# A change to a kernel

A Trainium2 kernel in Tile. Each change is traced through the code before it is run; then its result is given, and at the end why.

## The inputs

From the reference program:

~~~python
kernel_name = 'mk_conv_seq_d1_conv_nchw512_10f044'
def setup_inputs(seed: int = 0):
    np.random.seed(seed)
    _w = jnp.asarray
    def _rec_inputs():
        import jax
        import jax.numpy as jnp
        _gk = jax.random.key(seed)
        x = 7.22e-05 + 1 * jax.random.normal(jax.random.fold_in(_gk, 1), (16, 512, 32, 32), jnp.float32)
        return x
    x = _rec_inputs()
    def _L0_conv_setup():
        import jax, jax.numpy as jnp
        import numpy as np
        NUM_HEADS = 4
        NUM_GROUPS = 8
        EPS = 1e-05
        key = jax.random.key(seed)
        ks = jax.random.split(key, 4)
        b, c, h, w = (16, 512, 32, 32)
        x = jax.random.normal(ks[0], (b, c, h, w), dtype=jnp.float32)
        norm_gamma = jnp.ones((c,), dtype=jnp.float32)
        norm_beta = jnp.zeros((c,), dtype=jnp.float32)
        qkv_w = jax.random.normal(ks[1], (3 * c, c), dtype=jnp.float32) * c ** (-0.5)
        qkv_b = jnp.zeros((3 * c,), dtype=jnp.float32)
        proj_w = jax.random.normal(ks[2], (c, c), dtype=jnp.float32) * c ** (-0.5)
        proj_b = jnp.zeros((c,), dtype=jnp.float32)
        return {'x': x, 'norm_gamma': norm_gamma, 'norm_beta': norm_beta, 'qkv_w': qkv_w, 'qkv_b': qkv_b, 'proj_w': proj_w, 'proj_b': proj_b}
    _L0_conv_all = _L0_conv_setup()
    _L0_conv_in = {k: v for k, v in _L0_conv_all.items() if k in ('norm_gamma', 'norm_beta', 'qkv_w', 'qkv_b', 'proj_w', 'proj_b', )}
    del _L0_conv_all
    return {
        "x": x,
        "L0_conv_norm_gamma": _L0_conv_in["norm_gamma"],
        "L0_conv_norm_beta": _L0_conv_in["norm_beta"],
        "L0_conv_qkv_w": _L0_conv_in["qkv_w"],
        "L0_conv_qkv_b": _L0_conv_in["qkv_b"],
        "L0_conv_proj_w": _L0_conv_in["proj_w"],
        "L0_conv_proj_b": _L0_conv_in["proj_b"],
    }
~~~

## The kernel

This version passes the check below. Parts that the changes do not touch are left out, as marked.

~~~python
import math
from contextlib import ExitStack, nullcontext
import concourse.bass as bass
import concourse.tile as tile
from concourse import mybir
from concourse.bass import ds, ts
from concourse.masks import make_identity
from concourse._compat import with_exitstack
F32 = mybir.dt.float32
I32 = mybir.dt.int32
AF = mybir.ActivationFunctionType
ALU = mybir.AluOpType
AX = mybir.AxisListType
P = 128
HEADS = 4
GROUPS = 8
EPS = 1e-5
BLK = 32
HALF = 512
LIMIT = 1e20
URGENT = 40
class Norm:
    def __init__(self, nc, gn, ps, avg, neghalf, gamma, beta, ncc, n, tags=("acc", "acc")):
# ... lines 24 to 26 left out
        self.pin = lambda ins: ins
    def chunk(self, mv, x, c):
        for step in self.chunk_steps(mv, x, c):
            step()
# ... lines 31 to 38 left out
    def group(self, mv, first=0):
        for step in self.group_steps(mv, first):
            step()
        return self.result
    def group_steps(self, mv, first=0, sign=1.0):
# ... lines 44 to 52 left out
        def scale():
            ins = nc.vector.tensor_mul(tile_("sc"), t["rstd"], self.gamma[:, first : first + k])
            self.result = t["mu"], t["sc"]
            return ins
        return [
            lambda: nc.tensor.matmul(bank("pm"), self.avg, mv[:, :, 0], start=True, stop=True),
            lambda: nc.vector.tensor_sub(tile_("d"), mv[:, :, 0], t["pm"]),
            lambda: nc.vector.tensor_mul(tile_("d2"), t["d"], t["d"]),
            lambda: nc.vector.tensor_add(tile_("vv"), t["d2"], mv[:, :, 1]),
            lambda: nc.vector.tensor_scalar_mul(tile_("mu"), t["pm"], sign),
            lambda: nc.tensor.matmul(bank("pv"), self.avg, t["vv"], start=True, stop=True),
            lambda: nc.vector.tensor_scalar_add(tile_("ve"), t["pv"], EPS),
            lambda: nc.gpsimd.tensor_tensor(
                tile_("rstd"), t["ve"], self.neghalf[:, :k], ALU.pow
            ),
            scale,
        ]
    def shift(self, mu, sc, first=0):
        nc, k = self.nc, mu.shape[1]
        t = self.gn.tile([P, k], F32, tag="t", name="t")
        self.pin(nc.vector.tensor_mul(t, mu, sc))
        sh = self.gn.tile([P, k], F32, tag="sh", name="sh")
        self.pin(nc.vector.tensor_sub(sh, self.beta[:, first : first + k], t))
        return sh
    def apply(self, xn, x, sc, sh, c, on_scalar):
        i = slice(c, c + 1)
        if on_scalar:
            return self.nc.scalar.activation(
                xn, x, AF.Identity, bias=sh[:, i], scale=sc[:, i]
            )
        return self.nc.vector.tensor_scalar(xn, x, sc[:, i], sh[:, i], ALU.mult, ALU.add)
# ... lines 84 to 96 left out
):
    nc = tc.nc
    B, C, N = x.shape
    NCC = C // P
    NH2 = N // HALF
    NB = N // P
    GC = C // GROUPS
    SCALE = 1.0 / math.sqrt(C // HEADS)
    assert C // HEADS == P and P % GC == 0 and GC % 32 == 0 and NCC == 4 and NH2 == 2
    dims = (B, C, N, NCC, NH2, NB, GC, SCALE)
# ... lines 107 to 133 left out
KC = 2
# ... lines 135 to 184 left out
def fast_path(ctx, tc, x, sources, out, consts, flag, dims):
    nc = tc.nc
    B, C, N, NCC, NH2, NB, GC, SCALE = dims
# ... lines 188 to 201 left out
    lpool = ctx.enter_context(tc.tile_pool(name="l", bufs=1))
    upool = ctx.enter_context(tc.tile_pool(name="u", bufs=2))
    ypool = ctx.enter_context(tc.tile_pool(name="y", bufs=2))
    gn = ctx.enter_context(tc.tile_pool(name="gn", bufs=2))
    dpool = ctx.enter_context(tc.tile_pool(name="rows", bufs=4, space=DRAM))
    kept = ctx.enter_context(tc.tile_pool(name="kept", bufs=1, space=DRAM))
    ps_s = ctx.enter_context(tc.tile_pool(name="ps_s", bufs=2, space=PSUM))
    ps_o = ctx.enter_context(tc.tile_pool(name="ps_o", bufs=1, space=PSUM))
    ps_a = ctx.enter_context(tc.tile_pool(name="ps_a", bufs=2, space=PSUM))
    opening_banks = ExitStack()
    banks = {"first": opening_banks.enter_context(
        tc.tile_pool(name="ps_y", bufs=2, space=PSUM)
    )}
    def other_banks():
        opening_banks.close()
        banks["own"] = ctx.enter_context(tc.tile_pool(name="ps_z", bufs=1, space=PSUM))
    spans = one.tile([BLK, B * HEADS], F32, name="spans")
    ones = one.tile([BLK, 1], F32, name="ones")
    table = one.tile([P, 2, BLK], F32, name="table")
    xs, xb, vs, qs, ks, os_, ob = {}, {}, {}, {}, {}, {}, {}
    mvs, scaled, xw, qw = {}, {}, {}, {}
    old = min(OLD, B)
    every_x = xpool.tile([P, NCC * N], F32, tag="x", name="x")
    def load_x(b, chunks=range(NCC)):
        for c in chunks:
# ... lines 227 to 235 stand in the diff
    home = {
        h: tpool.tile([P, 4, HALF], F32, tag=f"home{h}", name=f"home_{h}") for h in "AB"
    }
    load_x(0)
    primer = one.tile([BLK, 1], F32, name="primer")
    nc.gpsimd.memset(ones, 1.0)
    nc.scalar.activation(primer, ones, AF.Exp)
    nc.vector.memset(avg, 0.0)
    for g in range(P // GC):
        nc.vector.memset(avg[ts(g, GC), ts(g, GC)], 1.0 / GC)
    nc.vector.memset(neghalf, -0.5)
    eps = one.tile([P, 1], F32, name="eps")
    nc.vector.memset(eps, EPS)
    nc.gpsimd.memset(table, 0.0)
    for t, src in ((gamma_sb, gamma), (beta_sb, beta)):
        nc.gpsimd.dma_start(t, src)
    norm = Norm(nc, gn, ps_o, avg, neghalf, gamma_sb, beta_sb, NCC, N, ("o0", "o1"))
    def stats_steps(b, c):
        mean, spread_ = table[:, 0, c : c + 1], table[:, 1, c : c + 1]
        t = {}
        def first():
# ... lines 257 to 266 left out
            nc.scalar.activation(t["junk"], xs[b, c], AF.Identity, accum_out=sums[:, 0:1])
            nc.scalar.mul(mean, sums[:, 0:1], 1.0 / N)
            nc.scalar.mul(sums[:, 1:2], sums[:, 0:1], -1.0 / N)
        def second():
            sums = t["sums"]
            nc.scalar.activation(
                t["junk"], xs[b, c], AF.Square, bias=sums[:, 1:2], accum_out=spread_
            )
        return first, second
    def stats_chunk(b, c):
        run(stats_steps(b, c))
    def stats_group(b):
# ... lines 279 to 282 left out
        def gather():
            t["all"] = lpool.tile([P, N], F32, tag="tt", name=f"groups_{b}")
            rows = t["all"][:, : 6 * BLK].rearrange("p (s j) -> p s j", s=3)
            both = t["both"] = t["all"][:, 6 * BLK : 6 * BLK + 2]
            ve = t["all"][:, 6 * BLK + 2 : 6 * BLK + 3]
# ... lines 288 to 291 left out
            v.bn_aggr(both, rows.rearrange("p s j -> p j s"))
            v.tensor_scalar_add(ve, both[:, 1:2], EPS)
            nc.gpsimd.tensor_tensor(both[:, 1:2], ve, neghalf[:, 0:1], ALU.pow)
        def scale():
            back = t["all"][:, 8 * BLK : 10 * BLK].rearrange("p (s j) -> p s j", s=2)
            v.transpose(back, t["both"].unsqueeze(2).to_broadcast([P, 2, BLK]))
            sc = gn.tile([P, NCC], F32, tag="sc", name="sc")
            v.tensor_mul(sc, back[:, 1, k], gamma_sb)
            sh = norm.shift(back[:, 0, k], sc)
            for c in range(NCC):
                scaled[b, c] = sc, sh, c
        def part(n, step):
            with tc.issue_after(added[b - 1, 1, n].ins), tc.high_priority(2 * URGENT):
                step()
        first, second = (2, 3) if b == 1 else (3, 4) if b <= old else (2, 2)
        return [lambda: part(first, gather), lambda: part(second, scale)]
    def normalise(b, c, half, on_scalar=True):
        t = xs[b, c][:, ts(half, HALF)]
        sc, sh, i = scaled[b, c]
        return norm.apply(t, t, sc, sh, i, on_scalar)
# ... lines 312 to 359 left out
        to = dst.rearrange("p (r k) d -> p r k d", k=KC)
# ... lines 361 to 435 left out
    def keep_factors(site, groups, t, sums, eng):
# ... lines 437 to 443 left out
        for g, have in groups:
# ... lines 445 to 447 left out
            for c in range(2):
                eng.dma_start(store[site, g, c][:, o, 0:2, :], t[:, i, :, c, :])
            eng.dma_start(store[site, g, 0][:, o, 2, :], s1[:, i])
            eng.dma_start(store[site, g, 0][:, o, 3, :], s2[:, i])
            eng.dma_start(store[site, g, 1][:, o, 2, :], s4[:, i])
    wv, beside, between = {}, {}, {}
    def stage_v():
# ... lines 455 to 463 left out
        for n in ("a11", "a21", "a22", "a12"):
            r, kk = int(n[1]) - 1, int(n[2]) - 1
            for k in range(KC):
                nc.sync.dma_start(
                    wv[n][:, k, :], qkv_wT[ts(KC * kk + k, P), ds(base + r * HC, HC)]
                )
    def keep_kept(site, part, eng):
        if site == "v":
            t = rpool.tile([P, 4, HALF], F32, tag=f"r{part}", name=f"kv_tt_{part}")
            tt = t[:, :2].rearrange("p s (f d) -> p s f d", d=P)
            beside["s4"] = t[:, 2].rearrange("p (f d) -> p f d", d=P)
        else:
            tt = lpool.tile([P, 2, 4, P], F32, tag="tt", name=f"kproj_tt_{part}")
        if part == 0 and site == "proj":
            beside["s4"] = beside["spare"].rearrange("p (f d) -> p f d", d=P)
        if part == 0:
            keep_factors(
                site, ((0, (0, 1)), (1, (0, 1))),
                beside["v"].rearrange("p f (k c d) -> p f k c d", k=KC, c=2),
                (tt[:, 0], tt[:, 1], beside["s4"]), eng,
            )
            return
        for i, (n, g, o) in enumerate((("s3", 2, 0), ("a22", 2, 1), ("s4", 3, 0))):
            one = slice(i, i + 1)
            keep_factors(
                site, ((g, (o,)),),
                wv[n].rearrange("p k (c d) -> p k c d", c=2).unsqueeze(1),
                (tt[:, 0, one], tt[:, 1, one], beside["s4"][:, one]), eng,
# ... lines 492 to 501 left out
    def run(units):
        for u in units:
            u()
    def strassen(name, mm, out_, width=HALF, upper_first=False, copy=None, seeded=False):
# ... lines 506 to 514 left out
        def kept_copy(n):
# ... lines 516 to 518 left out
            with tc.high_priority(URGENT):
# ... lines 520 to 522 left out
        def p1():
# ... lines 524 to 529 left out
            with tc.high_priority(URGENT):
# ... lines 531 to 556 left out
        units = {1: p1, 2: p2, 3: p3, 4: p4, 5: p5, 6: p6, 7: p7}
        return [units[i] for i in ((1, 5, 2, 6, 7, 4, 3) if upper_first else ORDER)]
    results_of = {}
    shift = {"now": 0, "next": 0}
    def two_levels(name, site, b, blocks, finish, sums="make", homes="BBBB", prepare=None):
# ... lines 562 to 564 left out
        def placed():
            return tc.high_priority(URGENT) if opening else nullcontext()
        def part(g, i, row=None):
# ... lines 568 to 590 left out
        def make_sum(g, m):
# ... lines 592 to 597 left out
            with ExitStack() as order:
                if sums == "keep" and g == 0 and m in ("t1", "t2"):
                    order.enter_context(tc.issue_after(added[b - 1, 1, NB - 1].ins))
                    order.enter_context(tc.high_priority(URGENT))
# ... lines 602 to 613 left out
        def group_units(g):
# ... lines 615 to 629 left out
            def mm(acc, j, first):
# ... lines 631 to 633 left out
                with tc.issue_after(latest["product"].ins) if last else nullcontext():
                    for i in range(n):
                        latest["product"] = nc.tensor.matmul(
# ... lines 637 to 639 left out
            def out_(which, a, c=None):
# ... lines 641 to 648 left out
                else:
                    if g == 0:
                        turns = b < old and (b > 0 or site not in range(PAIRS))
                        turns = turns and (site != "proj" or b + 1 < old)
                        shift["now"] = shift["next"] if turns else 0
                        shift["next"] = (shift["next"] + turns) % 3
                    R[g] = rpool.tile(
                        [P, 2, 2, HALF], F32, tag=f"r{(g - shift['now']) % 3}",
# ... lines 657 to 663 left out
                with (
                    tc.high_priority(2 * URGENT if first else URGENT),
# ... lines 666 to 671 left out
            def empty(dst, src, row):
# ... lines 673 to 679 left out
                for i, f in enumerate(group):
# ... lines 681 to 684 left out
                    nc.scalar.activation(
                        dst[:, i, :], src[:, i, :], AF.Identity,
                        bias=projb_sb[:, o : o + 1],
# ... lines 688 to 692 left out
            def unit(*steps):
                def one():
                    for f in steps:
# ... lines 696 to 701 left out
            def end():
                combine(g)
                if g == len(OUTER) - 1:
                    with placed():
                        run(pending)
# ... lines 707 to 732 left out
        def add(o, i, j, row=None):
            def one():
                latest["added"] = nc.vector.tensor_add(
                    part(*o, row), part(*i, row), part(*j, row)
                )
            pending.append(one)
        def done(which, i, j):
            if prepare:
                pending.append(lambda: finish(which, part(*i), None))
                pending.append(lambda: finish(which, None, part(*j)))
                return
            pending.extend(
                lambda r=r: finish(which, r, part(*i, r), part(*j, r)) for r in range(2)
            )
        def combine(g):
            if g == 1 and opening:
                pending.append(lambda: result("c11", 0))
                add((1, 1), (0, 0), (1, 1), 0)
                add((1, 0), (1, 1), (0, 1), 0)
                def lower():
                    with tc.issue_after(latest["outer"].ins):
                        result("c11", 1)
                        nc.vector.tensor_add(part(1, 1, 1), part(0, 0, 1), part(1, 1, 1))
                pending.extend((lambda: None, lower))
            elif g == 1:
                if site == "v":
                    add((1, 1), (0, 0), (1, 1))
                done("c11", (0, 0), (1, 0))
                if site != "v":
                    add((1, 1), (0, 0), (1, 1))
                add((1, 0), (1, 1), (0, 1))
            elif g == 2 and opening:
                add((2, 0), (1, 1), (2, 0), 0)
            elif g == 2:
                add((2, 0), (1, 1), (2, 0))
                done("c22", (2, 0), (0, 1))
                done("c21", (2, 0), (2, 1))
                if prepare:
                    pending.append(lambda: finish("c12", part(1, 0), None))
            elif g == 3 and opening:
                def rest():
                    result("c12", 0)
                    beside["scores"] = latest["result"]
                    with tc.issue_after(latest["result"].ins):
                        for o, i, j in (((1, 0), (1, 1), (0, 1)), ((2, 0), (1, 1), (2, 0))):
                            nc.vector.tensor_add(part(*o, 1), part(*i, 1), part(*j, 1))
# ... lines 779 to 786 left out
            elif g == 3 and prepare:
                pending.append(lambda: finish("c12", None, part(3, 0)))
# ... lines 789 to 793 left out
        def result(which, r):
# ... lines 795 to 798 left out
            latest["result"] = finish(which, r, part(*i, r), part(*j, r))
# ... lines 800 to 812 left out
    def qk_groups(b, pair):
        def finish(which, r, a, c):
# ... lines 815 to 818 left out
            return nc.vector.scalar_tensor_tensor(
                st[b, h][:, ts(half, HALF)], a, qkb_sb[:, i : i + 1], c, ALU.add, ALU.add
# ... lines 821 to 826 left out
    def v_units(b, jj):
        def mm(acc, i, first):
            wi, bn = wv[FACTORS[i][0]], FACTORS[i][1]
            for k in range(KC):
                for g in range(2):
# ... lines 832 to 838 left out
                    run(between.pop((jj, i, 2 * k + g), ()))
# ... lines 840 to 852 left out
    def v_groups(b):
        rows = {}
        def finish(which, h, a, c):
            pair, half = int(which[1]) - 1, int(which[2]) - 1
            if h == 0:
                rows["to"] = ypool.tile(
                    [P, KC, HALF], F32, tag="y", name=f"vt_{b}_{pair}_{half}"
                )
            t = c if which == "c22" else a
            i = 2 * pair + h
            nc.vector.scalar_tensor_tensor(t, a, vb_sb[:, i : i + 1], c, ALU.add, ALU.add)
# ... lines 864 to 867 left out
        to = u.rearrange("p (q i j) -> p j q i", q=n, i=BLK)
# ... lines 869 to 878 left out
    def read_v(b, pair, half, rows):
        n = P // BLK
        if (b, pair) not in vs:
            vs[b, pair] = vpool.tile(
                [P, NH2, 2, P, NB // NH2], F32, tag="v", name=f"v_{b}_{pair}"
# ... lines 884 to 891 left out
    def wide_x(b, r, n):
        return xw[b][:, ts(r, KC * N)].rearrange("p (k n) -> p k n", k=KC)[
            :, :, ds(S3[n], W3)
        ]
    def thirds(b):
# ... lines 897 to 904 left out
        def parts(G):
# ... lines 906 to 908 left out
        def block(G, i, r, ch):
            f = THIRDS[G % count][i]
            if f in RAW_B:
                return xw[b][:, ds(raw_at(f, r, ch), H3)]
# ... lines 913 to 916 left out
        def all_blocks(G, r, ch):
            group = THIRDS[G % count]
            if group[0] in RAW_B:
# ... lines 920 to 923 left out
                return xw[b][:, ds(begin, 2 * d)].rearrange(
                    "p (i q) -> p i q", q=d
                )[:, :, ds(first_ - begin, H3)]
            return forms[G][:, r, : size(G), ts(ch, H3)]
        def make_forms(G):
            p, g = parts(G)
# ... lines 930 to 935 left out
            for i, (f, op, a, c) in enumerate(FORMS_B[g]):
                made[f] = forms[G][:, :, i, :]
                eng = nc.vector
                (eng.tensor_add if op == "+" else eng.tensor_sub)(made[f], of(a), of(c))
# ... lines 940 to 947 left out
        def make_sum(G, m):
            p, g = parts(G)
# ... lines 950 to 961 left out
            with ExitStack() as order:
                if G == 0 and m in ("t1", "t2"):
                    order.enter_context(tc.issue_after(added[b - 1, 1, NB - 1].ins))
                    order.enter_context(tc.high_priority(URGENT))
# ... lines 966 to 979 left out
        def load_weights(G, t):
            p, g = parts(G)
# ... lines 982 to 987 left out
        def sum_weights(G):
            p, g = parts(G)
            if raw(G):
                w = [wts[G, t] for t in range(2)]
                with tc.issue_after(late["third"].ins), tc.high_priority(URGENT):
                    inner_weights(w, size(G), ("s1",))
        def more_weights(G):
            if raw(G):
                w = [wts[G, t] for t in range(2)]
                with tc.high_priority(URGENT):
                    behind(added[max(added)], lambda: inner_weights(w, size(G), ("s3",)))
        def keep_weights(G, t):
            p, g = parts(G)
            if raw(G) and not (first and G in SECOND):
                nc.sync.dma_start(store3[p, g, t], wts[G, t][:, : size(G)])
        def evict(dst, src, row, G):
            p, g = parts(G)
# ... lines 1005 to 1012 left out
            for i, f in enumerate(group):
# ... lines 1014 to 1016 left out
                nc.scalar.activation(
                    dst[:, i, :], src[:, i, :], AF.Identity, bias=column(BIASED[f], p, row)
# ... lines 1019 to 1032 left out
        def group_units(G):
# ... lines 1034 to 1043 left out
                    latest["product"] = nc.tensor.matmul(
                        acc[:, ts(i, H3)], wts[G, t][:, i, slot, :], moving,
                        start=(start and i == 0), stop=True, skip_group_check=True,
                    )
            def out_(which, a, c=None):
# ... lines 1049 to 1056 left out
                step = slots[-1] - slots[0] if n > 1 else 1
# ... lines 1058 to 1099 left out
            def unit(k):
                def one():
# ... lines 1102 to 1107 left out
                    if waiting and late["heads"]:
                        run(waiting)
# ... lines 1110 to 1115 left out
        def turn_part(p, h, part):
            half, q = divmod(part, 2)
# ... lines 1118 to 1123 left out
            to = u[:, h].rearrange("p (q i j) -> p j q i", q=n, i=BLK)[:, ds(2 * q, 2)]
            of = made["vt"][:, h, ts(part, Q)].rearrange("p (j q i) -> p j q i", q=n, i=BLK)
# ... lines 1126 to 1139 left out
        def combine(G):
            p, g = parts(G)
# ... lines 1142 to 1144 left out
            def op(add, o, i, j, frees=()):
                def one():
                    a, c = at(i), at(j)
                    (nc.vector.tensor_add if add else nc.vector.tensor_sub)(at(o), a, c)
                    free(*frees)
                pending.append((G, one))
            def final(m, n, add, i, j, frees=()):
                def qk():
                    head_tiles(b, p)
                    dst = qw[b, p][m // 2][:, :, ds(S3[n], W3)]
                    (nc.vector.tensor_add if add else nc.vector.tensor_sub)(dst, at(i), at(j))
# ... lines 1156 to 1161 left out
                def v():
                    if "vt" not in made:
                        made["vt"] = vpool.tile([P, KC, N], F32, tag="v", name=f"vt_{b}")
                    (nc.vector.tensor_add if add else nc.vector.tensor_sub)(
                        made["vt"][:, :, ds(S3[n], W3)], at(i), at(j)
# ... lines 1167 to 1169 left out
            def alone(m, n, i, scale):
                def one():
                    head_tiles(b, p)
                    for row in range(2):
                        dst = qw[b, p][m // 2][:, row, ds(S3[n], W3)]
                        nc.scalar.activation(
                            dst, at(i, row), AF.Identity,
                            bias=column("k-v" if m else "q+v", p, row), scale=scale,
# ... lines 1178 to 1184 left out
            def turn(*parts_):
                for h in range(2):
                    for part in parts_:
                        pending.append((G, lambda h=h, part=part: turn_part(p, h, part)))
# ... lines 1189 to 1258 left out
    def form_steps(p, c):
        made = {}
        def load():
            for m, base in enumerate((0, 2 * C, C)):
                nc.sync.dma_start(
                    builder["tiles"][m // 2][:, ds(2 * (m % 2), 2)],
                    qkv_wT[:, ds(base + p * Q + c * P, P)].rearrange(
# ... lines 1266 to 1273 left out
        def add(first, last):
            def of(what):
                return quads(2 * what[0] + what[1]) if isinstance(what, tuple) else made[what]
            for f, op, a, e in FORMS_A[first:last]:
                eng = nc.vector
                made[f] = slot(f)
                made["last"] = (eng.tensor_add if op == "+" else eng.tensor_sub)(
                    made[f], of(a), of(e)
                )
        def send(first, last):
            t = builder["tiles"]
            for i, n, src in (
                (0, 4, t[2]), (4, 2, t[1][:, 2:4]), (6, 1, t[0][:, ds(OVER[6], 1)]),
                (7, 1, t[0][:, ds(OVER[14], 1)]), (8, 3, spare),
            ):
                if first <= i < last:
                    nc.sync.dma_start(forms_kept[p, c][:, ds(i, n)], src)
        def send_raw():
            for f, n in ((9, 2), (4, 1), (5, 1)):
                m, k = RAW_A[f]
                t = builder["tiles"][(2 * m + k) // 4]
                nc.sync.dma_start(
                    forms_kept[p, c][:, ds(kept_a.index(f), n)],
                    t[:, ds((2 * m + k) % 4, n)],
# ... lines 1298 to 1301 left out
        return (
            load, lambda: behind(added[max(added)], lambda: add(0, 3)),
            lambda: behind(added[max(added)], lambda: add(3, 6)),
            first_sends,
            lambda: behind(added[max(added)], lambda: add(6, 9)),
            lambda: behind(added[max(added)], lambda: add(9, 11)), lambda: send(6, 11),
        )
    def load_quads(p, g, c, w, eng):
        at = [kept_a.index(f) for f in THIRDS[g]]
        if len(at) == 2 and at[1] == at[0] + 1:
            eng.dma_start(w[:, :, 0:2, :], forms_kept[p, c][:, ds(at[0], 2)])
            return
        for i, k in enumerate(at):
            eng.dma_start(w[:, i, 0:2, :], forms_kept[p, c][:, k])
# ... lines 1316 to 1346 left out
    def lay_builder():
        def at(head, half, step):
            s, h = divmod(half + 16 * head, 2)
            extras.setdefault((s, h), []).append(step)
# ... lines 1351 to 1356 left out
        for head, tasks in BUILD:
            for what, half, *pace in tasks:
                if what == "clear":
                    at(head, half, builder.clear)
                elif what == "forms":
                    steps = form_steps(*chunks.pop(0))
                    for i, step in zip(FORM_STEPS[pace[0]], steps):
                        at(head, half + i, step)
# ... lines 1365 to 1374 left out
    def v_block(b, h, j):
        v, n = vs[b, h // 2], NB // NH2
        return v[:, h % 2, j, :] if b == 0 else v[:, j // n, h % 2, :, j % n]
    def proj_groups(b):
# ... lines 1379 to 1384 left out
        def prepare(which):
# ... lines 1386 to 1389 left out
            eng = nc.sync if own else nc.gpsimd
            dma = eng.dma_start(t, place(which)(x))
# ... lines 1392 to 1411 left out
    steps = B * HEADS * NB
# ... lines 1413 to 1421 left out
    def score(s, half):
        b, h, j = where(s)
        sc = ps_s.tile([P, HALF], F32, tag="s", name=f"s_{s}_{half}")
        with tc.issue_after(latest["product"].ins) if s + half == 0 else nullcontext():
# ... lines 1426 to 1430 left out
        with tc.high_priority(URGENT):
            exps[s] = nc.scalar.activation(ps[s][:, ts(half, HALF)], sc, AF.Exp, scale=SCALE)
        if not (h == 1 and j == 6 and 0 < b < B - 1):
            running_sum(s, half)
    def running_sum(s, half):
        b, h, j = where(s)
        by_half = b == B - 1
        i = ts(half, HALF) if by_half else ds(0, N)
# ... lines 1439 to 1448 left out
    def denominators(b, h):
# ... lines 1450 to 1454 left out
        part = lpool.tile([P, N // BLK], F32, tag="part", name=f"part_{b}_{h}")
        nc.vector.tensor_reduce(part, tt, AX.X, ALU.add)
        l = lpool.tile([BLK, 4, BLK], F32, tag="l", name=f"l_{b}_{h}")
        nc.vector.tensor_add(l[:, 0, :], part[ts(0, BLK), :], part[ts(1, BLK), :])
        nc.vector.tensor_add(l[:, 1, :], part[ts(2, BLK), :], part[ts(3, BLK), :])
# ... lines 1460 to 1483 left out
    def spread_inverse(b, h, step):
        if step == 0:
# ... lines 1486 to 1492 left out
    def last_division(b, h):
# ... lines 1494 to 1496 left out
        for half in range(NH2):
# ... lines 1498 to 1521 left out
    def divide(b, h):
        r = rinv.pop((b, h))
        for i in (ts(0, HALF), ts(1, HALF)) if b == B - 1 else (ds(0, N),):
            nc.vector.tensor_mul(os_[b, h][:, i], os_[b, h][:, i], r[:, i])
    def bias_of_v(b, h):
        nc.scalar.activation(os_[b, h], os_[b, h], AF.Identity, bias=vb_sb[:, h : h + 1])
    def spread(plan, units, first, last):
        for i, u in enumerate(units):
            plan[first + i * (last - first) // len(units)].append(u)
# ... lines 1531 to 1536 left out
    def products(plan, units, last, sizes=None):
        spread(plan, [None] * len(units), 0, last or NB)
        sizes = SIZES[sizes or last]
        assert sum(sizes) == len(units)
        for n in sizes:
            halfway.append(units[:n])
            units = units[n:]
# ... lines 1544 to 1559 left out
    def last_loads(what):
        if what == "x":
            late["y"] = []
            for c in range(NCC):
                t = every_x[:, ts(c, N)]
                for i in (ds(0, HALF), ds(HALF, Q), ds(HALF + Q, Q)) if c == 0 else (
                    ds(0, HALF), ds(HALF, HALF)
# ... lines 1567 to 1599 left out
    def last_bias():
        with tc.issue_after(exps[max(exps)].ins):
            for c in range(NCC):
                nc.scalar.activation(
                    late["y"][c], late["y"][c], AF.Identity, bias=projb_sb[:, c : c + 1]
                )
    def last_projection(b):
        y, bl = late["y"], ob[b]
        x_, w_, z_, kept_ = {}, {}, {}, {}
        def mm(acc, r, p, first, ks=range(KC), columns=slice(None)):
            for k in ks:
                latest["product"] = nc.tensor.matmul(
                    acc, late["w"][p][:, ds((r * KC + k) * P, P)],
                    bl[FACTORS[p][1]][k][:, columns], start=(first and k == 0), stop=(k == KC - 1), skip_group_check=True,
                )
        def add(row, r, half, a, done):
# ... lines 1616 to 1635 left out
        with tc.high_priority(URGENT):
# ... lines 1637 to 1647 left out
        with tc.high_priority(URGENT), tc.issue_after(latest["difference"].ins):
            late["span"]()
            total, row = late["total"]
            summed = nc.vector.tensor_reduce(total[:, :1], spans, AX.X, ALU.add)
        for r in range(2):
            mm(z_[r], r, 2, True, (1,))
            with tc.issue_after(summed.ins):
                latest["added"] = add(0, r, 0, z_[r], True)
# ... lines 1656 to 1666 left out
        with tc.high_priority(URGENT), tc.issue_after(latest["added"].ins):
            nc.vector.transpose(row, total)
            nc.vector.tensor_reduce(all_, row[:1], AX.X, ALU.add)
# ... lines 1670 to 1672 left out
        with tc.issue_after(tested.ins):
            for r in range(2):
                add(0, r, 1, kept_["u2", r], False)
            add(0, 0, 1, w_[0], True)
        for r in range(2):
            mm(x_[r], r, 7, False)
            copy(r, "u3")
            add(1, r, 1, kept_["u3", r], True)
            add(1, r, 0, kept_["u3", r], False)
        mm(w_[1], 1, 3, True, (1,))
        add(0, 1, 1, w_[1], True)
        v = banks["own"].tile([P, HALF], F32, tag="y", name="lv_0")
        mm(v, 0, 4, True)
        add(1, 0, 0, v, True)
# ... lines 1687 to 1700 left out
    def plan_head(b, h):
# ... lines 1702 to 1709 left out
        if h == 0:
# ... lines 1711 to 1718 left out
            else:
# ... lines 1720 to 1722 left out
                for c in range(KC):
                    for half, step in enumerate(stats_steps(1, c)):
                        plan[4 + 2 * c].append(lambda step=step: behind_exp(step))
        elif h == 1:
# ... lines 1727 to 1733 left out
            else:
# ... lines 1735 to 1737 left out
                units = [
                    lambda c=c: behind_exp(lambda: stats_chunk(b + 1, c)) for c in chunks
                ]
                if b >= old:
                    for c in chunks:
                        for i, step in enumerate(stats_steps(b + 1, c)):
                            at = (0, 1, 2, 2, 3, 4, 4, 5)[2 * c + i]
                            add_at(plan, at, lambda step=step: behind_exp(step))
                elif b > 0:
                    for i, u in enumerate(units):
                        n = plan[(3 + i) // 2]
                        n.insert(0 if i % 2 else len(n), u)
                else:
                    spread(plan, units, 1, 3)
                gather, scale = stats_group(b + 1)
                if b == 0:
                    plan[3].append(gather)
                    plan[4].insert(0, scale)
                elif b >= old:
                    add_at(plan, 7, gather)
                    add_at(plan, 7, scale)
                else:
                    plan[4].insert(0, gather)
                    plan[5].insert(0, scale)
                for r in range(2):
                    units = [
                        lambda c=c, half=half: normalise(b + 1, c, half, b > 0 or c % 2 == 1)
                        for c in range(KC * r, KC * r + KC) for half in range(NH2)
                    ]
                    if b >= old:
                        for i, u in enumerate(units):
# ... lines 1769 to 1772 left out
                    plan[5 + r] += units if b > 0 else [
                        lambda u=u: behind_exp(u) for u in units
# ... lines 1775 to 1777 left out
            if b == 0:
                for part in range(2):
                    plan[1 + part].append(lambda part=part: behind(
                        latest["worst"], lambda: keep_kept("v", part, nc.sync)
                    ))
                plan[5].append(stage_proj)
        elif b + 1 == B:
            if h == 2:
                units = two_levels("last", "proj", b, lambda: late["two"], None)[0]
                late["units"] = units[2:]
                products(plan, units[:2], NB, "last 2")
# ... lines 1789 to 1792 left out
            else:
                os_[b, h] = opool.tile([P, N], F32, tag="o", name=f"o_{b}_{h}")
                products(plan, late["units"], NB, "last 3")
# ... lines 1796 to 1826 left out
    def warm(n, name):
        acc = ps_s.tile([P, HALF], F32, tag="s", name=name)
        for _ in range(n):
            ins = nc.tensor.matmul(acc[:, :P], avg, avg, start=True, stop=True)
            tc.keep_in_program_order(ins)
    def open_image(units):
        pin = tc.keep_in_program_order
        mvs[0] = gn.tile([P, NCC, 2], F32, tag="mv", name="mv_0")
        mean, var = ([mvs[0][:, c, i : i + 1] for c in range(NCC)] for i in range(2))
        act, dve = nc.scalar, nc.vector
        def sum_(o, i, j, add=False, eng=dve):
            return pin((eng.tensor_add if add else eng.tensor_sub)(o, i, j))
        class Chain:
            def __init__(self, *chunks):
# ... lines 1841 to 1844 left out
                self.pm = [
# ... lines 1846 to 1848 left out
            def small(self, n, k=None):
                k, n = k or len(self.c), f"{n}{self.c[0]}"
                return gn.tile([P, k], F32, tag=n, name=f"{n}_{self.c[0]}")
            def pivot(self, i, column):
                pin(nc.tensor.matmul(self.pm[i], avg, column, start=True, stop=True))
            def about_on_scalar(self, i):
                c, sq = self.c[i], self.small("sq", 1)
                pin(act.activation(
                    self.e[:, i, 0:1], self.pm[i], AF.Identity, scale=-1.0, bias=mean[c]
                ))
                pin(act.activation(sq, self.pm[i], AF.Square, scale=-1.0, bias=mean[c]))
                pin(act.activation(self.e[:, i, 1:2], sq, AF.Identity, bias=var[c]))
            def about(self, i):
                c, d = self.c[i], self.e[:, i, 0:1]
                pin(dve.tensor_sub(d, mean[c], self.pm[i]))
                pin(dve.scalar_tensor_tensor(
                    self.e[:, i, 1:2], d, d, var[c], ALU.mult, ALU.add
                ))
            def product(self):
                bank = ps_s.tile([P, HALF], F32, tag="s", name=f"pe_{self.c[0]}")
                n = 2 * len(self.c)
                pin(nc.tensor.matmul(
                    bank[:, :n], avg, self.e.rearrange("p c k -> p (c k)"),
                    start=True, stop=True,
                ))
                t = bank[:, :n].rearrange("p (c k) -> p c k", k=2)
                self.off, self.both = t[:, :, 0], t[:, :, 1]
            def power_on_scalar(self):
                sq, ve, rest = self.small("d2"), self.small("ve"), self.small("rest")
                pin(act.activation(sq, self.off, AF.Square))
                pin(act.activation(rest, self.both, AF.Identity, bias=eps))
# ... lines 1880 to 1889 stand in the diff
                self.rstd = self.small("rstd")
                return pin(nc.gpsimd.tensor_tensor(
                    self.rstd, ve, neghalf[:, : len(self.c)], ALU.pow
                ))
            def minus_mean(self):
                self.mu = self.small("mu")
                pin(dve.tensor_scalar_mul(self.mu, self.off, -1.0))
# ... lines 1897 to 1902 stand in the diff
                    self.sc, self.rstd, gamma_sb[:, self.c[0] : self.c[-1] + 1]
                ))
            def shift(self, i):
                c, o = self.c[i], slice(i, i + 1)
                scaled[0, c] = self.sc, self.sh, i
                pin(dve.scalar_tensor_tensor(
                    self.sh[:, o], self.mu[:, o], self.sc[:, o], beta_sb[:, c : c + 1],
                    ALU.mult, ALU.add,
                ))
        def stats_on_vector(c):
            st = gn.tile([P, NH2, 6], F32, tag="st", name=f"st_{c}")
            steps = [
                lambda h=h: pin(dve.bn_stats(st[:, h, :], xs[0, c][:, ts(h, HALF)]))
                for h in range(NH2)
            ]
            steps.append(lambda: pin(
                dve.bn_aggr(mvs[0][:, c, :], st.rearrange("p h s -> p (h s)"))
            ))
            return steps, st[:, 0, 1:2]
        def stats_on_scalar(c):
            junk = lpool.tile([P, N], F32, tag="tt", name="junk_0")
            off = gn.tile([P, 1], F32, tag="off", name="off")
            root = math.sqrt(N)
            def first():
                pin(act.activation(
                    junk, xs[0, c], AF.Identity, scale=1.0 / N, accum_out=mean[c]
                ))
            def second():
                pin(act.mul(off, mean[c], -1.0 / root))
                pin(act.activation(
                    junk, xs[0, c], AF.Square, bias=off, scale=1.0 / root, accum_out=var[c]
                ))
            return first, second
        def quarter(c, i):
            t = xs[0, c][:, ts(i, Q)]
# ... lines 1938 to 1999 stand in the diff
        lower.minus_mean()
        sum_(wv["s2"], wv["s1"], wv["a11"])
        with tc.high_priority(URGENT):
            lower.scale()
        for i in range(2):
            lower.shift(i)
        for half in range(NH2):
            for c in range(KC, NCC):
                pin(normalise(0, c, half, c % 2 == 1))
        for k in range(KC):
            last = sum_(bl["t2"][k], bl["b22"][k], bl["t1"][k])
        with tc.issue_after(last.ins):
            for k in range(KC):
                nc.vector.tensor_sub(bl["t3"][k], bl["t2"][k], bl["b11"][k])
            nc.vector.tensor_sub(wv["s3"], wv["a11"], wv["a21"])
            for k in range(KC):
                nc.vector.tensor_sub(bl["t4"][k], bl["b21"][k], bl["t2"][k])
            nc.vector.tensor_sub(wv["s4"], wv["a12"], wv["s2"])
        return last
    stage_v()
    stage_blocks(0)
# ... lines 2021 to 2027 stand in the diff
            next(groups[i])()
    next_v, next_qk = [], [qk_groups(0, 1)]
    with tc.issue_after(opened.ins):
        ahead["qk_0_1"]()
    stage_blocks(1)
    stage_sums(1)
    biased = {(h + 2) * NB + 2: h for h in range(HEADS - 1)}
    biased[HEADS * NB + 6] = HEADS - 1
    lay_builder()
    plan = []
    for s in range(steps + 1):
        units = []
        if s < steps:
            b, h, j = where(s)
            if j == 0:
                left = carry.pop() if carry else []
                plan = plan_head(b, h)
                if left:
                    halfway[0] = left + halfway[0]
            units = plan[j]
            if j == NB - 1 and h == 2 and b + 1 < old:
                next_v.append(v_groups(b + 1))
                next_qk.append(qk_groups(b + 1, 1))
                units.append(ahead[f"v_{b + 1}"])
        if NB < s < steps and s % NB == 1:
            denominators(*where(s - 2)[:2])
        for half in range(NH2):
            if s < steps:
# ... lines 2056 to 2070 left out
            if halfway and s < steps:
                with order:
                    run(halfway.pop(0))
            n = (len(units) + 1) // 2
            run(u for u in units[half * n : (half + 1) * n] if u)
            run(extras.pop((s, half), ()))
# ... lines 2077 to 2079 left out
            if h == 1 and j > 0 and late.get("reads"):
                run(late.pop("reads"))
        if s < steps and h == 1 and j == 6 and 0 < b < B - 1:
# ... lines 2083 to 2085 left out
    with tc.high_priority(URGENT):
        denominators(B - 1, HEADS - 1)
    last_projection(B - 1)
def general_path(ctx, tc, x, sources, out, consts, dims):
    nc = tc.nc
    B, C, N, NCC, NH2, NB, GC, SCALE = dims
# ... lines 2092 to 2107 left out
    def product(lhs, rhs):
        acc = ps_a.tile([P, HALF], F32, tag="acc", name="g_acc")
        for c in range(NCC):
            nc.tensor.matmul(acc, lhs(c), rhs(c), start=(c == 0), stop=(c == NCC - 1))
        return acc
    with tc.For_i(0, B, 1) as b:
# ... lines 2114 to 2119 left out
        for c in range(NCC):
            nc.gpsimd.dma_start(xs[c], x[ds(b, 1), ts(c, P), :].rearrange("b p n -> (b p) n"))
            norm.chunk(mv, xs[c], c)
        mu, sc = norm.group(mv)
        sh = norm.shift(mu, sc)
        for c in range(NCC):
            norm.apply(xn[c], xs[c], sc, sh, c, True)
        for j in range(NB):
            acc = product(lambda c: xn[c][:, ts(j, P)], lambda c: wqkv[c][:, 2 * C : 3 * C])
            nc.scalar.copy(vs[j], acc)
        for h in range(HEADS):
            for w in range(2):
                i = w * HEADS + h
                for half in range(NH2):
                    acc = product(
                        lambda c: wqkv[c][:, ts(i, P)], lambda c: xn[c][:, ts(half, HALF)]
                    )
                    nc.scalar.activation(
                        q[w][:, ts(half, HALF)], acc, AF.Identity, bias=qkb_sb[:, i : i + 1]
# ... lines 2139 to 2141 left out
            for pair in range(NB // 2):
                s = ps_s.tile([P, 2, N], F32, tag="s", name="g_s")
                for i in range(2):
                    for half in range(NH2):
# ... lines 2146 to 2152 left out
                for i in range(2):
                    p = rows.tile([P, N], F32, tag="p", name="g_p")
                    nc.scalar.activation(
                        p, s[:, i, :], AF.Exp, bias=nmax[:, i : i + 1], scale=SCALE,
# ... lines 2157 to 2161 left out
            for qb, p in enumerate(ps):
                nc.scalar.activation(p, p, AF.Identity, scale=rinv[:, qb : qb + 1])
# ... lines 2164 to 2175 left out
                nc.scalar.activation(
                    o[h][:, ts(qb, P)], acc[:, :P], AF.Identity, bias=vb_sb[:, h : h + 1]
                )
        for i in range(NCC):
            for half in range(NH2):
                acc = product(lambda c: wproj[c][:, ts(i, P)], lambda c: o[c][:, ts(half, HALF)])
                y = work.tile([P, HALF], F32, tag="y", name="g_y")
                nc.scalar.activation(y, acc, AF.Identity, bias=projb_sb[:, i : i + 1])
                nc.gpsimd.tensor_add(y, y, xs[i][:, ts(half, HALF)])
                nc.gpsimd.dma_start(
                    out[ds(b, 1), ts(i, P), ts(half, HALF)].rearrange("b p n -> (b p) n"), y
                )
def kernel(**inputs):
# ... lines 2189 to 2211 left out
    args = [
        nc.dram_tensor(f"in_{n}", v.shape, mybir.dt.from_np(v.dtype), kind="ExternalInput").ap()
        for n, v in arrays.items()
    ]
    args.append(nc.dram_tensor("out_y", (b, c, h * w), F32, kind="ExternalOutput").ap())
    with tile.TileContext(nc) as tc:
        attention_block(tc, *args)
    r = run_bass_kernel_spmd(nc, [{f"in_{n}": v for n, v in arrays.items()}], core_ids=[0])
    return r.results[0]["out_y"].reshape(b, c, h, w)
~~~

## The check

Each version is built for the chip and then run in the instruction-level simulator with its race detector on. The run must end, and the outputs must be finite and agree with the reference within bounds. A version can fail by a data race, a semaphore race, a deadlock, NaN or inf, wrong values, a read of memory that it has not written, or a refusal by the build. The simulator fills memory that was never written with NaN and refuses most reads of bytes that still belong to an earlier tile. Tile gives a tile its slot at its first write; tiles of one tag take their slots in the order in which the code first writes them, while other ready work may be reordered; a deadlock over slots is found when the kernel is built. The race detector takes semaphore waits and drains, with what follows from them, as order. Queue order serves between TensorE's matmuls and transposes, except in the row-tile case below; on another engine it does not order a compute instruction's write after an earlier compute instruction's read, whatever the distance. It also counts as data races, when nothing orders them, two engines on one PSUM bank and 32-partition quadrant, reads included; two matmuls from different row tiles of one tiling mode into one bank and quadrant; and two Pool instructions in which different Q7 cores both read or both write the same 16 partitions, the cores being counted from each operand's start partition. A wait on an engine's compute instruction covers its earlier compute instructions. Most reads of SBUF or PSUM bytes last written under another tensor's name are refused, padding included.

## Change 1, to the kernel above

~~~diff
--- before.py
+++ after.py
@@ -227,9 +227,10 @@
             if b not in xw:
                 xw[b] = every_x
             xs[b, c] = xw[b][:, ts(c, N)]
-            for half in range(NH2 if b == 0 else 1):
-                i = ts(half, HALF) if b == 0 else ds(0, N)
-                eng = nc.gpsimd if b > 0 else nc.scalar if half == 1 else nc.sync
+            parts = 1 if b > 0 else 2 * NH2 if c == 0 else NH2
+            for part in range(parts):
+                i = ts(part, N // parts)
+                eng = nc.gpsimd if b > 0 else nc.scalar if part % 2 == 1 else nc.sync
                 dma = eng.dma_start(xs[b, c][:, i], x[b, ts(c, P), i])
                 if b > 0:
                     tc.keep_in_program_order(dma)
@@ -1880,10 +1881,15 @@
                 pin(act.activation(ve, sq, AF.Identity, scale=-1.0, bias=rest))
                 return self.root(ve)
             def power(self):
-                sq, ve = self.small("d2"), self.small("ve")
-                pin(act.activation(sq, self.off, AF.Square))
+                self.square()
+                return self.power_of_square()
+            def square(self):
+                self.sq = self.small("d2")
+                pin(act.activation(self.sq, self.off, AF.Square))
+            def power_of_square(self):
+                ve = self.small("ve")
                 pin(dve.scalar_tensor_tensor(
-                    ve, self.both, EPS, sq, ALU.add, ALU.subtract
+                    ve, self.both, EPS, self.sq, ALU.add, ALU.subtract
                 ))
                 return self.root(ve)
             def root(self, ve):
@@ -1897,6 +1903,12 @@
                 for i in range(len(self.c)):
                     o = slice(i, i + 1)
                     pin(dve.tensor_sub(self.mu[:, o], self.mu[:, o], self.pm[i]))
+            def minus_mean_on_scalar(self):
+                self.mu, off = self.small("mu"), self.e[:, 0, 0:1]
+                pin(act.activation(off, self.off, AF.Identity, scale=-1.0))
+                pin(act.activation(
+                    self.mu, self.pm[0], AF.Identity, scale=-1.0, bias=off
+                ))
             def scale(self):
                 self.sc, self.sh = self.small("sc"), self.small("sh")
                 pin(dve.tensor_mul(
@@ -1938,62 +1950,62 @@
             sc, sh, k = scaled[0, c]
             pin(norm.apply(t, t, sc, sh, k, i == c == 0))
         upper, lower = [Chain(c) for c in range(KC)], Chain(KC, KC + 1)
+        def urgent(step, *args):
+            with tc.high_priority(URGENT):
+                return step(*args)
         warm(9, "warm_0")
         steps, pivot = stats_on_vector(0)
         run(steps[:1])
         upper[0].pivot(0, pivot)
         run(steps[1:])
+        urgent(upper[0].about, 0)
         warm(3, "warm_1")
-        upper[0].about_on_scalar(0)
+        urgent(upper[0].product)
+        warm(4, "warm_2")
+        urgent(upper[0].power_on_scalar)
+        urgent(upper[0].minus_mean_on_scalar)
         steps, pivot = stats_on_vector(1)
         run(steps[:1])
         upper[1].pivot(0, pivot)
-        sum_c, square_c = stats_on_scalar(KC)
-        with tc.high_priority(URGENT):
-            upper[0].product()
-            warm(4, "warm_2")
-            upper[0].power_on_scalar()
         run(steps[1:])
-        with tc.high_priority(URGENT):
-            upper[1].about(0)
-            upper[0].minus_mean()
-            upper[1].product()
-        warm(5, "warm_3")
-        sum_c()
-        with tc.high_priority(URGENT):
-            upper[0].scale()
-            pooled = upper[1].power()
-            upper[0].shift(0)
-            quarter(0, 1)
+        urgent(upper[1].about, 0)
+        urgent(upper[1].product)
+        warm(2, "warm_3")
+        urgent(upper[1].square)
+        urgent(upper[0].scale)
+        urgent(upper[0].shift, 0)
+        urgent(quarter, 0, 1)
+        urgent(quarter, 0, 0)
+        pooled = urgent(upper[1].power_of_square)
+        urgent(upper[1].minus_mean_on_scalar)
         with tc.issue_after(pooled.ins):
             for t, src in ((qkb_sb, qk_b), (vb_sb, v_b), (projb_sb, proj_b)):
                 nc.gpsimd.dma_start(t, src)
-        quarter(0, 0)
+        sum_c, square_c = stats_on_scalar(KC)
+        sum_c()
         pin(normalise(0, 0, 1))
-        upper[1].minus_mean()
-        upper[1].scale()
-        upper[1].shift(0)
+        steps, pivot = stats_on_vector(NCC - 1)
+        run(steps[:1])
+        urgent(upper[1].scale)
+        urgent(upper[1].shift, 0)
         quarter(1, 0)
-        lower.pivot(0, mean[KC])
+        quarter(1, 1)
         square_c()
-        quarter(1, 1)
-        lower.about_on_scalar(0)
-        pin(normalise(0, 1, 1))
-        steps, pivot = stats_on_vector(NCC - 1)
-        run(steps)
         xb[0] = halves([xs[0, c] for c in range(NCC)], "x")
         bl = xb[0]
-        def urgent(step, *args):
-            with tc.high_priority(URGENT):
-                step(*args)
+        between[0, 1, 2] = [
+            lambda: urgent(lower.pivot, 0, mean[KC]),
+            lambda: urgent(lower.about_on_scalar, 0), lambda: pin(normalise(0, 1, 1)),
+        ]
         between[1, 1, 1] = [lambda: run(units[:1])]
         between[1, 1, 2] = [lambda: urgent(lower.pivot, 1, pivot)]
         run(units[1:2])
         sum_(bl["t1"][0], bl["b12"][0], bl["b11"][0])
         sum_(wv["s1"], wv["a21"], wv["a22"], True)
+        run(steps[1:])
         urgent(lower.about, 1)
         sum_(bl["t1"][1], bl["b12"][1], bl["b11"][1])
-        between[0, 5, 0] = [lambda: urgent(lower.product)]
+        between[0, 5, 1] = [lambda: urgent(lower.product), lambda: run(units[3:4])]
         run(units[2:3])
         with tc.high_priority(URGENT):
             beside["pow"] = lower.power()
@@ -2021,7 +2033,7 @@
     units = staggered([v_units(0, 0), v_units(0, 1)], (0, 0))
     opened = open_image(units)
     with tc.issue_after(opened.ins):
-        run(units[3:-1])
+        run(units[4:-1])
         stage_sums(0)
         groups = [iter(units[-1:])] + [iter(us) for us in qk_groups(0, 0)]
         for i in FIRST_UNITS:
~~~

### Trace

1. The hunks in order.
 - `load_x`: for b = 0, chunk 0 now arrives in four DMAs of 256 columns; the other chunks stay at two of 512, and b > 0 stays at one.
 - `Chain.power` is split into `square` (tag `d2`) and `power_of_square` (tag `ve`).
 - `minus_mean_on_scalar` is new: it writes `self.e[:, 0, 0:1]` and `mu`, and reads the product bank and `pm[0]`.
 - `open_image` is reordered. Its `ps_s` tiles, the `st` tiles, the in-place quarters of x, the keys of `between` and `units[3]` are touched.
 - After `open_image`, `run(units[3:-1])` becomes `run(units[4:-1])`.

2. Loading. For b = 0, c = 0, `parts` = 4 and `N // parts` = 256, so i covers 0:256, 256:512, 512:768 and 768:1024, on sync, scalar, sync, scalar. For c = 1, `parts` = 2 and i covers 0:512 and 512:1024. For b = 1, `parts` = 1 and i = 0:1024. Do two readers now rest on more than one DMA? `bn_stats(... xs[0, 0][:, ts(0, HALF)])` reads bytes of two DMAs on two queues. The Trainium skill's DMA page says completion is not FIFO, so each needs its own wait. Tile tracks each tile access and emits both. The union covers all 1024 columns, so nothing unwritten is read.

3. The first chain. `upper[0].about(0)` is now on VectorE: `tensor_sub(d, mean[c], self.pm[i])`, with one SBUF and one PSUM input, then `scalar_tensor_tensor` with d, d and var, all in SBUF. The PSUM page allows one PSUM tensor input, so this is legal. Its operands come from `bn_aggr` (`run(steps[1:])`) and from `upper[0].pivot`, both earlier in the code.

4. `minus_mean_on_scalar` on chain 0. `off` is `self.e[:, 0, 0:1]`, which the product matmul reads. Can ScalarE overwrite it too early? The overwriting instruction itself reads `self.off`, the result of that matmul, and Tile also records the write after read. After this method, no later reader of `e` appears for an upper chain. The values: off = -m, then mu = -pm + off = -(pm + m). The old form was -m minus pm, the same. Local `off` and attribute `self.off` stay distinct. Shapes are all [P, 1], and the bias is an SBUF [P, 1] operand. This method is never called on `lower`, whose `pm` has two entries; it keeps `minus_mean`.

5. The split power. `lower.power()` calls `self.square()` and then `power_of_square`. For `upper[1]`, `urgent(upper[1].square)` is traced first, so `self.sq` exists. `urgent` now has `return step(*args)`, and `root` returns the pinned instruction, so `pooled.ins` resolves. Chain tags carry `self.c[0]`, so `d21`, `ve1` and `mu1` do not compete with chain 0. The VectorE op reads `self.both` from PSUM and `sq` from SBUF.

6. The `s` slots, two of them. First writes: warm_0 (slot 0), warm_1 (1), pe_0 (0), warm_2 (1), pe_1, warm_3, then pe_2. pe_1 may take pe_0's slot; is every pe_0 reader traced before it? `power_on_scalar` and `minus_mean_on_scalar` of chain 0 both precede `urgent(upper[1].product)`. pe_1 is read by `square`, `power_of_square` and `minus_mean_on_scalar`, all traced before the lower product. No slot waits for a reader placed behind the next write. ScalarE and VectorE both touch pe_1's bank, and Tile serialises same-bank pairs of engines.

7. The `pm` banks. Their allocation is in left-out lines 1846 to 1848. What is printed: both upper chains finish with `pm` before `run(units[1:2])`, earlier than any lower pivot. `lower.pivot(0)` now comes after units[0] and units[1] have begun, where `lower.pivot(1)` already stood. Whether pm[0] shares a tag with the product accumulators cannot be seen.

8. Normalisation. `quarter(0, 1)` and `quarter(0, 0)` follow `shift`, which sets `scaled[0, 0]`, and chunk 0's statistics are complete by then. `upper[1].scale` needs `rstd` from `power_of_square` and `shift` needs `mu`, both earlier. Quarters (1, 0) and (1, 1) follow its shift. `st_3` is the third tile of tag `st` with two slots; st_0's readers, the pivot and `bn_aggr`, are long traced, so it fits.

9. The nested callbacks. `run(units[1:2])` begins jj = 1, product 1. At (1, 1, 1) it runs `units[:1]`; in that, at key (0, 1, 2), k = 1 and g = 0, the lower pivot runs. The pivot reads `mean[KC]`, written by `sum_c()`. `about_on_scalar(0)` reads `var[2]`, written by `square_c()`. Both are traced earlier. Is b12[1] needed before the moved `normalise(0, 1, 1)`? Its first printed reader is `sum_(bl["t1"][1], bl["b12"][1], bl["b11"][1])`, traced after units[1] returns, and the callback has popped by then. `sum_(bl["t1"][0], ...)` needs chunk 0 only.

10. Chunk 3. `lower.pivot(1, pivot)` at (1, 1, 2) reads `st[:, 0, 1:2]`, which needs only the half-0 `bn_stats`, run as `steps[:1]`. The name `pivot` is not rebound after that. `run(steps[1:])` then gives mean[3] and var[3] before `urgent(lower.about, 1)`. The lambdas for steps bind their own h.

11. units[3] inside units[2]. Key (0, 5, 1) is k = 0, g = 1, and the loop reaches it because `between.pop` lies in the g loop. `lower.product` first needs e for both chunks: `about_on_scalar(0)` and `about(1)` are done. If units[3] is the matching product 5 of jj = 1, it reads `t1[0]`, `t1[1]` and `s1`, all traced before `run(units[2:3])`. The tail `units[4:-1]` skips exactly the unit already run, so nothing is lost or doubled.

12. Does the nesting demand one more PSUM bank? Product 5 of jj = 0 is open while that of jj = 1 opens. `ps_a` has two slots and the opening's `ps_y` two; product 1 of both columns is already nested the same way. The accumulator lines 506 to 556 and 840 to 852 are left out, so the tag count cannot be closed. The same holds for any use there of `beside["pow"]`, which is set only after units[2]. In separate banks, the open group keeps its written bits, which the PSUM page scopes to bank and quadrant.

13. Ordering constraints. units[3] loses `tc.issue_after(opened.ins)`, a scheduling edge on VectorE only, so no data dependency goes with it. The pinned order follows code order, where every producer found above precedes its consumer; steps 3 to 11 show no backward edge. `beside["pow"] = lower.power()` follows the nested product, so `self.both` exists.

14. Weighing. No printed line gives a fault. The riskiest new access is the ScalarE overwrite of `e[:, 0, 0:1]`, closed by its own read of `self.off`, the output of the matmul that read `e`. The residual risk is a slot deadlock from units[3] nested in units[2] or from the later lower pivot, in unseen lines. The forecast is that the version passes.

Verdict before the run: it passes the check (chance of passing: 80 in 100).

### Result

The version passed the check.

## Why change 1 passed

A near version read memory that it had not written, or went out of bounds:

~~~text
RuntimeError: Attempt to read data for psum tensor pm_2_250 (id: 3) accessed memory that's potentially conflicting with
  - pm_0_246 (line 1847, id: 1)
~~~

From that version to this one:

~~~diff
--- before.py
+++ after.py
@@ -1992,9 +1992,10 @@
         quarter(1, 1)
         square_c()
-        lower.about_on_scalar(0)
-        pin(normalise(0, 1, 1))
         xb[0] = halves([xs[0, c] for c in range(NCC)], "x")
         bl = xb[0]
-        between[0, 1, 2] = [lambda: urgent(lower.pivot, 0, mean[KC])]
+        between[0, 1, 2] = [
+            lambda: urgent(lower.pivot, 0, mean[KC]),
+            lambda: urgent(lower.about_on_scalar, 0), lambda: pin(normalise(0, 1, 1)),
+        ]
         between[1, 1, 1] = [lambda: run(units[:1])]
         between[1, 1, 2] = [lambda: urgent(lower.pivot, 1, pivot)]
~~~

The delicate place is the lower chain's first pivot. `lower.pivot(0, mean[KC])` is the only printed writer of `lower.pm[0]`, and `about_on_scalar` reads `self.pm[i]` twice. The version defers the pivot into `between[0, 1, 2]`, which runs only inside `units[:1]`, itself started from `between[1, 1, 1]` during `run(units[1:2])`. A reader left in the straight code above `run(units[1:2])` would therefore be traced before its writer.

The near version did that: `lower.about_on_scalar(0)` stood above the `between` assignment. Its message refuses a read of `pm_2_250` because the bytes still conflict with `pm_0_246`, an upper chain's tile. The deciding rule: for most reads, as the check and the message show, a tile must be written under its own name before it is read, and Tile takes the dependencies between accesses from the order in which the code writes its instructions.

Here the same list holds the pivot, then `lambda: urgent(lower.about_on_scalar, 0)`, then `lambda: pin(normalise(0, 1, 1))`, and `run` calls them in that order. The rest of the inputs are ready: `sum_c()` and `square_c()` precede the units. `lower.about` for index 1, `lower.product` at `between[0, 5, 1]` and `lower.power()` all come later. `normalise(0, 1, 1)` still precedes `sum_(bl["t1"][1], bl["b12"][1], bl["b11"][1])`.

On a chip. No chip run of this version is shown, and a pass in the simulator leaves that open.

The trace in hindsight. The forecast was right. Step 9 comes nearest: it places the pivot in the nested callback and checks `mean[KC]` and `var[2]`, but never says that `about_on_scalar` also reads `pm[0]`, which that pivot writes. Step 13 covers it only in general words. Step 14 picks the overwrite of `e[:, 0, 0:1]` as the riskiest access; the near version's message points to `pm` instead.

Steps 7 and 12 leave open bank sharing and slots, with lines left out; step 11 guesses that `units[3]` is the matching product 5. The pass settles the slot and deadlock doubts for this build, and the message shows that `pm_2` reuses bytes of `pm_0`. Which product `units[3]` is stays open.

To carry over. When a change moves a PSUM write into a deferred callback, list every reader of that tile and check that each is traced after the callback runs, not merely after the line that registers it.
